# A change to a kernel

A Trainium2 kernel in Tile for eight cores. Each change is traced through the code before it is run; then its result is given, and at the end why.

## The reference

~~~python
import numpy as np
import jax
import jax.numpy as jnp
def _softmax(x, axis=-1):
    return jax.nn.softmax(x, axis=axis)
def _gelu(x):
    return jax.nn.gelu(x, approximate=True)
def _silu(x):
    return jax.nn.silu(x)
def _sigmoid(x):
    return jax.nn.sigmoid(x)
def _layernorm(x, axis=-1, eps=1e-05):
    m = jnp.mean(x, axis=axis, keepdims=True)
    v = jnp.var(x, axis=axis, keepdims=True)
    return (x - m) / jnp.sqrt(v + eps)
def _scatter_add(tgt, idx, src, axis=0):
    return tgt.at[idx].add(src)
def _segment_sum(src, seg, n):
    return jax.ops.segment_sum(src, seg, n)
kernel_name = 'mk_rec_standalone_d1_rec_r8_704400'
def setup_float32(seed: int=0):
    np.random.seed(seed)
    _w = jnp.asarray
    def _rec_inputs():
        import jax
        import jax.numpy as jnp
        _rk = jax.random.key(0)
        r_inputs = -0.00103678 + 1.00048 * jax.random.normal(jax.random.fold_in(_rk, 1), (512, 40, 16), jnp.float32)
        return r_inputs
    r_inputs = _rec_inputs()
    def _L0_rec_setup():
        import jax, jax.numpy as jnp
        import numpy as np
        B, M, D = (256, 40, 16)
        UNITS = [100, 100, 100]
        W_SCALE = 0.05
        key = jax.random.key(0)
        ks = jax.random.split(key, 6)
        inputs = jax.random.normal(ks[0], (B, M, D), dtype=jnp.float32)
        W0 = jax.random.normal(ks[1], (M, M, UNITS[0]), dtype=jnp.float32) * W_SCALE
        W1 = jax.random.normal(ks[2], (M, UNITS[0], UNITS[1]), dtype=jnp.float32) * W_SCALE
        W2 = jax.random.normal(ks[3], (M, UNITS[1], UNITS[2]), dtype=jnp.float32) * W_SCALE
        b0 = jnp.zeros((UNITS[0],), dtype=jnp.float32)
        b1 = jnp.zeros((UNITS[1],), dtype=jnp.float32)
        b2 = jnp.zeros((UNITS[2],), dtype=jnp.float32)
        lin_w = jax.random.normal(ks[4], (sum(UNITS), 1), dtype=jnp.float32) * W_SCALE
        lin_b = jnp.zeros((1,), dtype=jnp.float32)
        return {'inputs': inputs, 'W0': W0, 'W1': W1, 'W2': W2, 'b0': b0, 'b1': b1, 'b2': b2, 'lin_w': lin_w, 'lin_b': lin_b}
    _L0_rec_all = _L0_rec_setup()
    _L0_rec_in = {k: v for k, v in _L0_rec_all.items() if k in ('W0', 'W1', 'W2', 'b0', 'b1', 'b2', 'lin_w', 'lin_b')}
    del _L0_rec_all
    return {'r_inputs': r_inputs, 'L0_rec_W0': _L0_rec_in['W0'], 'L0_rec_W1': _L0_rec_in['W1'], 'L0_rec_W2': _L0_rec_in['W2'], 'L0_rec_b0': _L0_rec_in['b0'], 'L0_rec_b1': _L0_rec_in['b1'], 'L0_rec_b2': _L0_rec_in['b2'], 'L0_rec_lin_w': _L0_rec_in['lin_w'], 'L0_rec_lin_b': _L0_rec_in['lin_b']}
def reference_float32(r_inputs, L0_rec_W0, L0_rec_W1, L0_rec_W2, L0_rec_b0, L0_rec_b1, L0_rec_b2, L0_rec_lin_w, L0_rec_lin_b):
    import jax
    import jax.numpy as jnp
    def _L0_rec_ref(inputs, W0, W1, W2, b0, b1, b2, lin_w, lin_b):
        import jax, jax.numpy as jnp
        import numpy as np
        B, M, D = (256, 40, 16)
        UNITS = [100, 100, 100]
        W_SCALE = 0.05
        Ws = [W0, W1, W2]
        bs = [b0, b1, b2]
        base = inputs
        curr = base
        logit = []
        for Wk, bk in zip(Ws, bs):
            z = jnp.einsum('bid,bjd->bdij', base, curr)
            curr = jnp.einsum('bdij,ijh->bhd', z, Wk) + bk[None, :, None]
            logit.append(curr)
        pooled = jnp.sum(jnp.concatenate(logit, axis=1), axis=-1)
        out = pooled @ lin_w + lin_b
        return out
    y = _L0_rec_ref(r_inputs, L0_rec_W0, L0_rec_W1, L0_rec_W2, L0_rec_b0, L0_rec_b1, L0_rec_b2, L0_rec_lin_w, L0_rec_lin_b)
    return y
_drawn_inputs = setup_float32
def setup_float32(seed=0):
    import zlib
    import numpy as np
    out = dict(_drawn_inputs(seed))
    spreads = {'L0_rec_b0': (0.0, 0.1), 'L0_rec_b1': (0.0, 0.292), 'L0_rec_b2': (0.0, 0.294)}
    factors = {}
    for name, (base, spread) in spreads.items():
        noise = np.random.default_rng([zlib.crc32(name.encode()), seed]).standard_normal(out[name].shape)
        drawn = base * np.exp(spread * noise) if base else spread * noise
        out[name] = jnp.asarray(drawn.astype(out[name].dtype))
    for name, factor in factors.items():
        out[name] = (out[name] * factor).astype(out[name].dtype)
    return out
def setup_inputs():
    return {k: jnp.asarray(v).astype(jnp.bfloat16) for k, v in setup_float32(0).items()}
def reference(**inputs):
    out = reference_float32(**{k: v.astype(jnp.float32) for k, v in inputs.items()})
    return jax.tree.map(lambda v: v.astype(jnp.bfloat16), out)
~~~

## The kernel

This version passes the check below.

~~~python
import numpy as np
import concourse.bass as bass
import concourse.tile as tile
from concourse import mybir
BF16 = mybir.dt.bfloat16
F32 = mybir.dt.float32
MULT = mybir.AluOpType.mult
ADD = mybir.AluOpType.add
COPY = mybir.ActivationFunctionType.Copy
ENG = mybir.EngineType
M = 40
D = 16
H = 100
JL = 13
NC = 8
BK = 5
CH = 8
GR = 24
ROWS = BK * GR
KD = 60
WIN = M + 1
NT = 1024
NG = NC * JL
LC = BK
XROW = 128 - ROWS
KG = [128 if c < LC else ROWS + (c == LC) for c in range(CH)]
KC = [ROWS + (c == LC) for c in range(CH)]
C_ID, C_SEL = KD, KD + H
C_REP = C_SEL + CH * 128
C_END = C_REP + 128
NSEL = M + 1
def input_shard_spec():
    every = ("core_a", "core_b", "hbm")
    return {"r_inputs": (every, None, None), "L0_rec_W2": (every, None, None)}
def _const_table():
    t = np.zeros((H, C_END), np.float32)
    for p in range(H):
        for m in range(KD):
            t[p, m] = float(m % M == p % M)
    for k in range(BK):
        for i in range(GR):
            t[(CH * k + i) % M, C_REP + k * GR + i] = 0.5 if i < CH else 1.0
            for c in range(CH):
                t[CH * k + c, C_SEL + c * 128 + k * GR + i] = 1.0
    for i in range(XROW):
        t[M, C_REP + ROWS + i] = 1.0
        for c in range(LC):
            t[CH * c + i, C_SEL + c * 128 + ROWS + i] = 1.0
    t[M, C_SEL + LC * 128 + ROWS] = 1.0
    t[:H, C_ID:C_SEL] = np.eye(H)
    return t
def _fold_table():
    f = np.zeros((128, 8), np.float32)
    for p in range(128):
        f[p, p // D] = 1.0
    return f
def kernel(tc, ins, outs):
    nc = tc.nc
    x, w0, w1, w2 = ins["r_inputs"], ins["L0_rec_W0"], ins["L0_rec_W1"], ins["L0_rec_W2"]
    b0, b1, b2 = ins["L0_rec_b0"], ins["L0_rec_b1"], ins["L0_rec_b2"]
    lw, lb = ins["L0_rec_lin_w"], ins["L0_rec_lin_b"]
    out = outs[0]
    const_d = nc.inline_tensor(_const_table().astype(mybir.dt.np(BF16)), name="const_c")
    fold_d = nc.inline_tensor(_fold_table(), name="fold_c")
    with tc.sbuf_pool(name="sb", bufs=1) as sb, tc.psum_pool(name="ps", bufs=1) as ps:
        def bank(name):
            return ps.tile([128, 512], F32, name=name, tag="A", bufs=4)
        def pair(name):
            return ps.tile([128, NT], F32, name=name, tag="B", bufs=2)
        vT = sb.tile([M, H], BF16, name="vT")
        row = sb.tile([1, 64], BF16, name="row")
        rows = sb.tile([1, NC, 64], BF16, name="rows")
        w2t = sb.tile([H, 5, H], BF16, name="w2t")
        l2b = sb.tile([H, H], BF16, name="l2b")
        con = sb.tile([128, C_END], BF16, name="con")
        w1t = sb.tile([M, JL, H], BF16, name="w1t")
        xt = sb.tile([128, NT], BF16, name="xt")
        xp = sb.tile([128, NT], BF16, name="xp")
        P = sb.tile([128, CH, NT], BF16, name="P")
        wall = sb.tile([128, NC, H], BF16, name="wall")
        w0n = sb.tile([M, 5, H], BF16, name="w0n")
        w0t = sb.tile([M, 5, H], BF16, name="w0t")
        s0 = sb.tile([M, 5, H], BF16, name="s0")
        gall = sb.tile([128, NC, CH, JL], BF16, name="gall")
        s2 = sb.tile([KD, WIN, JL], BF16, name="s2")
        v2 = sb.tile([H, 1 + KD], BF16, name="v2")
        cs = sb.tile([128, 8, NG], F32, name="cs")
        vq = sb.tile([H, LC, 128], BF16, name="vq")
        R = sb.tile([128, 8], F32, name="R")
        vec = sb.tile([H, 2], BF16, name="vec")
        bt = sb.tile([H, 2], BF16, name="bt")
        lbt = sb.tile([1, 1], BF16, name="lbt")
        fold = sb.tile([128, 8], F32, name="fold")
        with tc.collective(
            replica_groups=[list(range(NC))],
            shared_outs=[vT[:], wall[0:ROWS], gall[0:ROWS], gall[ROWS:128, :, 0:LC, :], rows[:]], sems=4,
        ) as cc, tc.manual_schedule(engines={ENG.PE, ENG.DVE, ENG.Activation, ENG.Pool, ENG.SP}):
            sem_v, sem_w, sem_g, sem_o = cc.sems
            dummy = sb.tile([128, 512], BF16, name="dummy")
            warm = sb.tile([1, 1], F32, name="warm")
            nc.vector.memset(xt[:, 0:512], 1.0)
            nc.vector.memset(dummy[:], 0.0)
            nc.vector.memset(con[:, C_SEL:C_END], 0.0)
            nc.vector.memset(xt[:, 512:NT], 1.0)
            nc.scalar.activation(out=warm[:], in_=dummy[0:1, 0:1], func=COPY)
            pid = nc.scalar.partition_id()
            j0 = (13 * pid - 4 * ((pid + 1) >> 3)).with_bounds(min_val=0, max_val=H - JL)
            nc.sync.dma_start(out=w2t[:], in_=w2[:, :, :].rearrange("k h l -> h k l"))
            nc.sync.dma_start(out=l2b[:], in_=lw[200:300, :].rearrange("l o -> o l").to_broadcast([H, H]))
            xv = x[:, :, :].rearrange("b i d -> i b d")
            def load_x(h):
                nc.sync.dma_start(
                    out=xt[0:M, h * 512:(h + 1) * 512].rearrange("i (b d) -> i b d", d=D),
                    in_=xv[:, h * 32:(h + 1) * 32, :],
                )
            load_x(0)
            nc.sync.dma_start(out=con[0:NSEL, C_SEL:C_END], in_=const_d[0:NSEL, C_SEL:C_END])
            load_x(1)
            nc.scalar.dma_start(out=w1t[:], in_=w1[:, bass.ds(j0, JL), :])
            nc.scalar.dma_start(
                out=w0t[:], in_=w0[:, :, :].rearrange("a (k r) j -> a r k j", r=CH)[:, pid, :, :]
            )
            nc.scalar.dma_start(
                out=w0n[:], in_=w0[:, :, :].rearrange("(k r) a j -> r a k j", r=CH)[pid, :, :, :]
            )
            nc.gpsimd.dma_start(out=con[0:H, 0:C_SEL], in_=const_d[:, 0:C_SEL])
            nc.gpsimd.dma_start(out=vec[:], in_=lw[100:300, :].rearrange("(t h) o -> h (t o)", t=2))
            nc.gpsimd.dma_start(out=wall[ROWS:ROWS + 1, LC, :], in_=b0[:].unsqueeze(0))
            nc.gpsimd.dma_start(
                out=gall[ROWS:ROWS + 1, 0:7, LC, :], in_=lw[0:7 * JL, :].rearrange("(r j) o -> o r j", j=JL)
            )
            nc.gpsimd.dma_start(out=gall[ROWS:ROWS + 1, 7, LC, :], in_=lw[H - JL:H, :].rearrange("j o -> o j"))
            nc.gpsimd.dma_start(out=bt[:, 0:1], in_=b1[:].unsqueeze(1))
            nc.gpsimd.dma_start(out=bt[:, 1:2], in_=b2[:].unsqueeze(1))
            copied = {}
            for c in (6, 7):
                bs = sb.tile([ROWS, NT], BF16, name="bs", tag="bs", bufs=6)
                nc.sync.dma_start(out=bs[:], in_=xt[c:M:CH, :].unsqueeze(1).to_broadcast([BK, GR, NT]))
                copied[c] = bs
            nc.sync.dma_start(out=fold[:], in_=fold_d[:, :])
            nc.sync.dma_start(out=lbt[:], in_=lb[:].unsqueeze(1))
            nc.vector.memset(cs[:, :, 7 * JL:7 * JL + 1], 1.0)
            nc.vector.memset(cs[:, :, 7 * JL + 1:7 * JL + 4], 0.0)
            nc.vector.memset(vq[:], 0.0)
            def fill(n):
                wp = bank("wp")
                for _ in range(n):
                    nc.tensor.matmul(wp[:], lhsT=dummy[:, 0:128], rhs=dummy[:], start=True, stop=True)
            fill(7)
            v5 = sb.tile([H, 5], BF16, name="v5")
            with nc.allow_low_precision("V feeds a bf16 matmul"):
                for k in range(5):
                    junk = sb.tile([H, H], BF16, name="vjunk", tag="vjunk", bufs=2)
                    nc.vector.scalar_tensor_tensor(
                        out=junk[:], in0=w2t[:, k, :], scalar=1.0, in1=l2b[:], op0=MULT, op1=MULT,
                        accum_out=v5[:, k:k + 1],
                    )
            vp = bank("vp")
            nc.tensor.matmul(vp[0:5, 0:H], lhsT=v5[:], rhs=con[0:H, C_ID:C_SEL], start=True, stop=True)
            v5T = sb.tile([5, H], BF16, name="v5T")
            nc.vector.tensor_copy(out=v5T[:], in_=vp[0:5, 0:H])
            inc = cc.remote_dma_broadcast_einops(vT[:], v5T[:], remote_sem=sem_v, repeat="R k h -> S (R k) h")
            wid = con[0:M, 0:KD]
            pieces = dict(copied)
            def spread_half(c, h, dst, lo=C_SEL):
                nc.tensor.matmul(
                    dst, lhsT=con[:, lo + c * 128:lo + (c + 1) * 128], rhs=xt[:, h * 512:(h + 1) * 512],
                    start=True, stop=True,
                )
            def replicate(h):
                xr = bank("xr")
                spread_half(0, h, xr[:], lo=C_REP)
                return xr
            def keep(h, xr):
                nc.vector.tensor_copy(out=xp[:, h * 512:(h + 1) * 512], in_=xr[:])
            def spread(c):
                bp = pair("bp")
                for h in range(2):
                    spread_half(c, h, bp[:, h * 512:(h + 1) * 512])
                pieces[c] = bp
            def evac(c):
                bs = sb.tile([128, NT], BF16, name="bs", tag="bs", bufs=6)
                nc.scalar.activation(out=bs[:], in_=pieces[c][:], func=COPY)
                pieces[c] = bs
            def mult(c, eng=nc.vector):
                n = pieces[c].shape[0]
                eng.tensor_tensor(out=P[0:n, c, :], in0=pieces[c][:], in1=xp[0:n, :], op=MULT)
            def spread_direct(c):
                pieces[c] = [bank("bd"), bank("bd")]
                for h in range(2):
                    spread_half(c, h, pieces[c][h][:])
            def mult_half(c, h, src):
                n = slice(h * 512, (h + 1) * 512)
                nc.vector.tensor_tensor(out=P[:, c, n], in0=src, in1=xp[:, n], op=MULT)
            def spread_in_halves(c):
                bp = pair("bp")
                bs = sb.tile([128, NT], BF16, name="bs", tag="bs", bufs=6)
                pieces[c] = bs
                return bp, bs
            def piece_half(c, h, bp, bs):
                n = slice(h * 512, (h + 1) * 512)
                spread_half(c, h, bp[:, n])
                nc.scalar.activation(out=bs[:, n], in_=bp[:, n], func=COPY)
            w1T = sb.tile([H, JL, KD], BF16, name="w1T")
            def turn_w1(bk, j, n):
                w1p = bank("w1p")
                for o in range(n):
                    nc.tensor.matmul(w1p[0:H, o * KD:(o + 1) * KD], lhsT=w1t[:, j + o, :], rhs=wid, start=True, stop=True)
                dst = w1T[:, j:j + n, :].rearrange("h j k -> h (j k)")
                if bk == 0:
                    nc.scalar.activation(out=dst, in_=w1p[0:H, 0:n * KD], func=COPY)
                else:
                    nc.vector.tensor_copy(out=dst, in_=w1p[0:H, 0:n * KD])
            keep(0, replicate(0))
            first, second = spread_in_halves(0), spread_in_halves(1)
            piece_half(0, 0, *first)
            turn_w1(0, 0, 7)
            turn_w1(1, 7, 6)
            piece_half(1, 0, *second)
            xr1 = replicate(1)
            nc.vector.tensor_copy(out=v2[:, 0:1], in_=vec[:, 0:1])
            nc.gpsimd.tensor_tensor(out=s0[:], in0=w0n[:], in1=w0t[:], op=ADD)
            inc_w = 0
            for k in range(BK):
                for i, n in ((0, min(GR, M - CH * k)), (M - CH * k, GR - M + CH * k)):
                    if n > 0:
                        a, p = (CH * k + i) % M, GR * k + i
                        inc_w += cc.remote_dma_broadcast_einops(
                            wall[p:p + n], s0[a:a + n, k, :], remote_sem=sem_w, repeat="R a j -> S a R j"
                        )
            cc.wait_inc(sem_v, inc, acquire=[vT[:]])
            v2p = bank("v2p")
            nc.tensor.matmul(v2p[0:H, 0:KD], lhsT=vT[:], rhs=wid, start=True, stop=True)
            nc.vector.tensor_copy(out=v2[:, 1:1 + KD], in_=v2p[0:H, 0:KD])
            keep(1, xr1)
            piece_half(0, 1, *first)
            spread_half(1, 1, second[0][:, 512:NT])
            for bk, (j, n) in enumerate(((0, 7), (7, 6))):
                sp = bank("sp")
                spv = sp[0:KD, 0:n * WIN].rearrange("a (j k) -> a j k", k=WIN)
                for o in range(n):
                    nc.tensor.matmul(
                        spv[:, o, :], lhsT=w1T[:, j + o, :], rhs=v2[:, 0:WIN],
                        start=(o == 0), stop=False, skip_group_check=True,
                    )
                nc.tensor.matmul(
                    spv[:, :, 1:WIN], lhsT=v2[:, 1:1 + KD], rhs=w1T[:, j:j + n, 0:M],
                    start=False, stop=True, skip_group_check=True,
                )
                dst = s2[:, :, j:j + n].rearrange("a k j -> a j k")
                if bk == 0:
                    nc.vector.tensor_copy(out=dst, in_=spv)
                else:
                    nc.scalar.activation(out=second[1][:, 512:NT], in_=second[0][:, 512:NT], func=COPY)
                    nc.scalar.activation(out=dst, in_=spv, func=COPY)
            inc_g = 0
            for k in range(BK):
                inc_g += cc.remote_dma_broadcast_einops(
                    gall[GR * k:GR * k + GR].rearrange("a r c j -> a r (c j)"),
                    s2[CH * k:CH * k + GR, 1 + CH * k:1 + CH * k + CH, :].rearrange("a c j -> a (c j)"),
                    remote_sem=sem_g, repeat="R a f -> S a R f",
                )
                if k == 3:
                    mult(1, nc.gpsimd)
            for c in range(LC):
                inc_g += cc.remote_dma_broadcast_einops(
                    gall[ROWS:128, :, c, :], s2[CH * c:CH * c + XROW, 0, :], remote_sem=sem_g,
                    repeat="R i j -> S i R j",
                )
            accC = []
            def layer1(c, first=False, last=False):
                for t in range(8):
                    nc.tensor.matmul(
                        accC[t // 4][:, (t % 4) * H:(t % 4 + 1) * H], lhsT=P[0:KC[c], c, t * 128:(t + 1) * 128],
                        rhs=wall[0:KC[c], c, :], start=(first and t % 4 == 0), stop=last, skip_group_check=True,
                    )
            k0 = sb.tile([1, 1], F32, name="k0")
            for h in range(2):
                mult_half(0, h, pieces[0][:, h * 512:(h + 1) * 512])
            nc.vector.tensor_copy(
                out=vq[:, :, ROWS:128], in_=v2[:, 1:WIN].rearrange("h (c i) -> h c i", i=XROW)
            )
            spread_direct(5)
            for h in range(2):
                mult_half(5, h, pieces[5][h][:])
            for c in (2, 3):
                spread(c)
                evac(c)
            mult(2)
            mult(3, nc.gpsimd)
            cc.wait_inc(sem_w, inc_w, acquire=[wall[0:ROWS]])
            accC += [bank("accC"), bank("accC")]
            layer1(0, first=True)
            spread(4)
            evac(4)
            layer1(5)
            sm = pair("sm")
            for c in range(LC):
                nc.tensor.matmul(sm[:, c:c + 1], lhsT=vq[:, c, :], rhs=bt[:, 0:1], start=True, stop=True)
            nc.tensor.matmul(sm[0:1, 8:9], lhsT=vec[:, 0:1], rhs=bt[:, 0:1], start=True, stop=False)
            nc.tensor.matmul(sm[0:1, 8:9], lhsT=vec[:, 1:2], rhs=bt[:, 1:2], start=False, stop=True)
            layer1(2)
            layer1(1)
            mult(6)
            cc.wait_inc(sem_g, inc_g, acquire=[gall[0:ROWS], gall[ROWS:128, :, 0:LC, :]])
            nc.vector.tensor_copy(out=gall[:, 7, 0:LC, 0], in_=sm[:, 0:LC])
            nc.vector.memset(gall[:, 7, LC:CH, 0:1], 0.0)
            nc.vector.scalar_tensor_tensor(out=k0[:], in0=sm[0:1, 8:9], scalar=float(D), in1=lbt[:], op0=MULT, op1=ADD)
            mult(4)
            mult(7)
            layer1(6)
            layer1(4)
            layer1(3)
            layer1(7, last=True)
            for bk in range(2):
                av = accC[bk][:, 0:4 * H].rearrange("p (t j) -> p t j", j=H)
                nc.scalar.activation(out=cs[:, bk * 4:bk * 4 + 4, 0:7 * JL], in_=av[:, :, 0:7 * JL], func=COPY)
                nc.scalar.activation(out=cs[:, bk * 4:bk * 4 + 4, 7 * JL + 4:NG], in_=av[:, :, 7 * JL:H], func=COPY)
            for t in range(8):
                acc = pair("accG") if t < 2 else bank("accG")
                for c in range(CH):
                    nc.tensor.matmul(
                        acc[:, 0:NG], lhsT=P[0:KG[c], c, t * 128:(t + 1) * 128], rhs=gall[0:KG[c], :, c, :],
                        start=(c == 0), stop=(c == CH - 1),
                    )
                junk = sb.tile([128, NG], F32, name="junk", tag="junk", bufs=2)
                nc.vector.scalar_tensor_tensor(
                    out=junk[:], in0=acc[:, 0:NG], scalar=1.0, in1=cs[:, t, :],
                    op0=MULT, op1=MULT, accum_out=R[:, t:t + 1],
                )
            fin = pair("fin")
            for t in range(8):
                nc.tensor.matmul(fin[0:1, t * 8:(t + 1) * 8], lhsT=R[:, t:t + 1], rhs=fold[:], start=True, stop=True)
            nc.vector.tensor_scalar_add(out=row[:], in0=fin[0:1, 0:64], scalar1=k0[:])
            inc = cc.remote_dma_broadcast_einops(rows[:], row[:], remote_sem=sem_o, repeat="R p f -> S p R f")
            cc.wait_inc(sem_o, inc, acquire=[rows[:]])
        nc.sync.dma_start(out=out[:, :].rearrange("n o -> o n"), in_=rows[:].rearrange("p r f -> p (r f)"))
~~~

## The check

Each version is built for the chip and then run in the instruction-level simulator with its race detector on. The run must end, and the outputs must be finite and agree with the reference within bounds. A version can fail by a data race, a semaphore race, a deadlock, NaN or inf, wrong values, a read of memory that it has not written, or a refusal by the build. The simulator fills memory that was never written with NaN and refuses most reads of bytes that still belong to an earlier tile. Tile gives a tile its slot at its first write; tiles of one tag take their slots in the order in which the code first writes them, while other ready work may be reordered; a deadlock over slots is found when the kernel is built.

## Change 1, to the kernel above

~~~diff
--- before.py
+++ after.py
@@ -11,6 +11,7 @@
 M = 40
 D = 16
 H = 100
+JP = 16
 JL = 13
 NC = 8
 BK = 5
@@ -26,8 +27,11 @@
 KG = [128 if c < LC else ROWS + (c == LC) for c in range(CH)]
 KC = [ROWS + (c == LC) for c in range(CH)]
 C_ID, C_SEL = KD, KD + H
-C_REP = C_SEL + CH * 128
+SPREAD = 4
+C_REP = C_SEL + SPREAD * 128
 C_END = C_REP + 128
+COPIED = (5, 6, 7, 4)
+TWO_ONES = 1.0019378662109375
 NSEL = M + 1
 def input_shard_spec():
     every = ("core_a", "core_b", "hbm")
@@ -40,13 +44,12 @@
     for k in range(BK):
         for i in range(GR):
             t[(CH * k + i) % M, C_REP + k * GR + i] = 0.5 if i < CH else 1.0
-            for c in range(CH):
+            for c in range(SPREAD):
                 t[CH * k + c, C_SEL + c * 128 + k * GR + i] = 1.0
     for i in range(XROW):
         t[M, C_REP + ROWS + i] = 1.0
-        for c in range(LC):
-            t[CH * c + i, C_SEL + c * 128 + ROWS + i] = 1.0
-    t[M, C_SEL + LC * 128 + ROWS] = 1.0
+        for c in range(SPREAD):
+            t[LC * i + c, C_SEL + c * 128 + ROWS + i] = 1.0
     t[:H, C_ID:C_SEL] = np.eye(H)
     return t
 def _fold_table():
@@ -81,8 +84,9 @@
         w0n = sb.tile([M, 5, H], BF16, name="w0n")
         w0t = sb.tile([M, 5, H], BF16, name="w0t")
         s0 = sb.tile([M, 5, H], BF16, name="s0")
-        gall = sb.tile([128, NC, CH, JL], BF16, name="gall")
-        s2 = sb.tile([KD, WIN, JL], BF16, name="s2")
+        gall = sb.tile([128, NC, CH, JP], BF16, name="gall")
+        slin = sb.tile([M, JP], BF16, name="slin")
+        s2 = sb.tile([KD, WIN, JP], BF16, name="s2")
         v2 = sb.tile([H, 1 + KD], BF16, name="v2")
         cs = sb.tile([128, 8, NG], F32, name="cs")
         vq = sb.tile([H, LC, 128], BF16, name="vq")
@@ -98,50 +102,55 @@
             sem_v, sem_w, sem_g, sem_o = cc.sems
             dummy = sb.tile([128, 512], BF16, name="dummy")
             warm = sb.tile([1, 1], F32, name="warm")
-            nc.vector.memset(xt[:, 0:512], 1.0)
             nc.vector.memset(dummy[:], 0.0)
+            nc.vector.memset(xt[:, 0:512].bitcast(F32), TWO_ONES)
             nc.vector.memset(con[:, C_SEL:C_END], 0.0)
-            nc.vector.memset(xt[:, 512:NT], 1.0)
-            nc.scalar.activation(out=warm[:], in_=dummy[0:1, 0:1], func=COPY)
-            pid = nc.scalar.partition_id()
-            j0 = (13 * pid - 4 * ((pid + 1) >> 3)).with_bounds(min_val=0, max_val=H - JL)
+            nc.vector.memset(xt[:, 512:NT].bitcast(F32), TWO_ONES)
+            xv = x[:, :, :].rearrange("b i d -> i b d")
+            def load_x(h, eng):
+                eng.dma_start(
+                    out=xt[0:M, h * 512:(h + 1) * 512].rearrange("i (b d) -> i b d", d=D),
+                    in_=xv[:, h * 32:(h + 1) * 32, :],
+                )
             nc.sync.dma_start(out=w2t[:], in_=w2[:, :, :].rearrange("k h l -> h k l"))
             nc.sync.dma_start(out=l2b[:], in_=lw[200:300, :].rearrange("l o -> o l").to_broadcast([H, H]))
-            xv = x[:, :, :].rearrange("b i d -> i b d")
-            def load_x(h):
-                nc.sync.dma_start(
-                    out=xt[0:M, h * 512:(h + 1) * 512].rearrange("i (b d) -> i b d", d=D),
-                    in_=xv[:, h * 32:(h + 1) * 32, :],
-                )
-            load_x(0)
-            nc.sync.dma_start(out=con[0:NSEL, C_SEL:C_END], in_=const_d[0:NSEL, C_SEL:C_END])
-            load_x(1)
-            nc.scalar.dma_start(out=w1t[:], in_=w1[:, bass.ds(j0, JL), :])
-            nc.scalar.dma_start(
+            load_x(0, nc.scalar)
+            nc.scalar.activation(out=warm[:], in_=dummy[0:1, 0:1], func=COPY)
+            pid = nc.sync.partition_id()
+            j0 = (13 * pid - 4 * ((pid + 1) >> 3)).with_bounds(min_val=0, max_val=H - JL)
+            nc.sync.dma_start(out=w1t[:], in_=w1[:, bass.ds(j0, JL), :])
+            nc.sync.dma_start(
                 out=w0t[:], in_=w0[:, :, :].rearrange("a (k r) j -> a r k j", r=CH)[:, pid, :, :]
             )
-            nc.scalar.dma_start(
+            nc.sync.dma_start(
                 out=w0n[:], in_=w0[:, :, :].rearrange("(k r) a j -> r a k j", r=CH)[pid, :, :, :]
             )
+            nc.scalar.dma_start(out=con[0:NSEL, C_SEL:C_END], in_=const_d[0:NSEL, C_SEL:C_END])
+            load_x(1, nc.scalar)
             nc.gpsimd.dma_start(out=con[0:H, 0:C_SEL], in_=const_d[:, 0:C_SEL])
             nc.gpsimd.dma_start(out=vec[:], in_=lw[100:300, :].rearrange("(t h) o -> h (t o)", t=2))
             nc.gpsimd.dma_start(out=wall[ROWS:ROWS + 1, LC, :], in_=b0[:].unsqueeze(0))
             nc.gpsimd.dma_start(
-                out=gall[ROWS:ROWS + 1, 0:7, LC, :], in_=lw[0:7 * JL, :].rearrange("(r j) o -> o r j", j=JL)
-            )
-            nc.gpsimd.dma_start(out=gall[ROWS:ROWS + 1, 7, LC, :], in_=lw[H - JL:H, :].rearrange("j o -> o j"))
+                out=gall[ROWS:ROWS + 1, 0:7, LC, 0:JL], in_=lw[0:7 * JL, :].rearrange("(r j) o -> o r j", j=JL)
+            )
+            nc.gpsimd.dma_start(out=gall[ROWS:ROWS + 1, 7, LC, 0:JL], in_=lw[H - JL:H, :].rearrange("j o -> o j"))
             nc.gpsimd.dma_start(out=bt[:, 0:1], in_=b1[:].unsqueeze(1))
             nc.gpsimd.dma_start(out=bt[:, 1:2], in_=b2[:].unsqueeze(1))
             copied = {}
-            for c in (6, 7):
-                bs = sb.tile([ROWS, NT], BF16, name="bs", tag="bs", bufs=6)
+            for c in COPIED:
+                bs = sb.tile([ROWS, NT], BF16, name="bs", tag="bs", bufs=CH)
                 nc.sync.dma_start(out=bs[:], in_=xt[c:M:CH, :].unsqueeze(1).to_broadcast([BK, GR, NT]))
                 copied[c] = bs
+                if c < LC:
+                    nc.sync.dma_start(out=P[ROWS:128, c, :], in_=xt[c:M:LC, :])
             nc.sync.dma_start(out=fold[:], in_=fold_d[:, :])
             nc.sync.dma_start(out=lbt[:], in_=lb[:].unsqueeze(1))
+            nc.vector.memset(P[96:128, LC, :].bitcast(F32), TWO_ONES)
+            nc.vector.memset(s2[:], 0.0)
+            nc.vector.memset(slin[:], 0.0)
+            nc.vector.memset(vq[:], 0.0)
             nc.vector.memset(cs[:, :, 7 * JL:7 * JL + 1], 1.0)
             nc.vector.memset(cs[:, :, 7 * JL + 1:7 * JL + 4], 0.0)
-            nc.vector.memset(vq[:], 0.0)
             def fill(n):
                 wp = bank("wp")
                 for _ in range(n):
@@ -179,7 +188,7 @@
                     spread_half(c, h, bp[:, h * 512:(h + 1) * 512])
                 pieces[c] = bp
             def evac(c):
-                bs = sb.tile([128, NT], BF16, name="bs", tag="bs", bufs=6)
+                bs = sb.tile([128, NT], BF16, name="bs", tag="bs", bufs=CH)
                 nc.scalar.activation(out=bs[:], in_=pieces[c][:], func=COPY)
                 pieces[c] = bs
             def mult(c, eng=nc.vector):
@@ -194,7 +203,7 @@
                 nc.vector.tensor_tensor(out=P[:, c, n], in0=src, in1=xp[:, n], op=MULT)
             def spread_in_halves(c):
                 bp = pair("bp")
-                bs = sb.tile([128, NT], BF16, name="bs", tag="bs", bufs=6)
+                bs = sb.tile([128, NT], BF16, name="bs", tag="bs", bufs=CH)
                 pieces[c] = bs
                 return bp, bs
             def piece_half(c, h, bp, bs):
@@ -207,19 +216,15 @@
                 for o in range(n):
                     nc.tensor.matmul(w1p[0:H, o * KD:(o + 1) * KD], lhsT=w1t[:, j + o, :], rhs=wid, start=True, stop=True)
                 dst = w1T[:, j:j + n, :].rearrange("h j k -> h (j k)")
-                if bk == 0:
-                    nc.scalar.activation(out=dst, in_=w1p[0:H, 0:n * KD], func=COPY)
-                else:
-                    nc.vector.tensor_copy(out=dst, in_=w1p[0:H, 0:n * KD])
+                nc.scalar.activation(out=dst, in_=w1p[0:H, 0:n * KD], func=COPY)
             keep(0, replicate(0))
-            first, second = spread_in_halves(0), spread_in_halves(1)
+            first = spread_in_halves(0)
             piece_half(0, 0, *first)
             turn_w1(0, 0, 7)
             turn_w1(1, 7, 6)
-            piece_half(1, 0, *second)
             xr1 = replicate(1)
             nc.vector.tensor_copy(out=v2[:, 0:1], in_=vec[:, 0:1])
-            nc.gpsimd.tensor_tensor(out=s0[:], in0=w0n[:], in1=w0t[:], op=ADD)
+            nc.vector.tensor_tensor(out=s0[:], in0=w0n[:], in1=w0t[:], op=ADD)
             inc_w = 0
             for k in range(BK):
                 for i, n in ((0, min(GR, M - CH * k)), (M - CH * k, GR - M + CH * k)):
@@ -228,13 +233,16 @@
                         inc_w += cc.remote_dma_broadcast_einops(
                             wall[p:p + n], s0[a:a + n, k, :], remote_sem=sem_w, repeat="R a j -> S a R j"
                         )
+            mult_half(0, 0, pieces[0][:, 0:512])
             cc.wait_inc(sem_v, inc, acquire=[vT[:]])
             v2p = bank("v2p")
             nc.tensor.matmul(v2p[0:H, 0:KD], lhsT=vT[:], rhs=wid, start=True, stop=True)
             nc.vector.tensor_copy(out=v2[:, 1:1 + KD], in_=v2p[0:H, 0:KD])
             keep(1, xr1)
             piece_half(0, 1, *first)
-            spread_half(1, 1, second[0][:, 512:NT])
+            spread(1)
+            evac(1)
+            mult_half(0, 1, pieces[0][:, 512:NT])
             for bk, (j, n) in enumerate(((0, 7), (7, 6))):
                 sp = bank("sp")
                 spv = sp[0:KD, 0:n * WIN].rearrange("a (j k) -> a j k", k=WIN)
@@ -251,8 +259,8 @@
                 if bk == 0:
                     nc.vector.tensor_copy(out=dst, in_=spv)
                 else:
-                    nc.scalar.activation(out=second[1][:, 512:NT], in_=second[0][:, 512:NT], func=COPY)
                     nc.scalar.activation(out=dst, in_=spv, func=COPY)
+            nc.vector.tensor_copy(out=slin[:, 0:JL], in_=s2[0:M, 0, 0:JL])
             inc_g = 0
             for k in range(BK):
                 inc_g += cc.remote_dma_broadcast_einops(
@@ -261,12 +269,11 @@
                     remote_sem=sem_g, repeat="R a f -> S a R f",
                 )
                 if k == 3:
-                    mult(1, nc.gpsimd)
-            for c in range(LC):
-                inc_g += cc.remote_dma_broadcast_einops(
-                    gall[ROWS:128, :, c, :], s2[CH * c:CH * c + XROW, 0, :], remote_sem=sem_g,
-                    repeat="R i j -> S i R j",
-                )
+                    mult(5, nc.gpsimd)
+            inc_g += cc.remote_dma_broadcast_einops(
+                gall[ROWS:128, :, 0:LC, :], slin[:].rearrange_multi_partition("(i c) j -> i c j", c=LC),
+                remote_sem=sem_g, repeat="R i c j -> S i R c j",
+            )
             accC = []
             def layer1(c, first=False, last=False):
                 for t in range(8):
@@ -275,43 +282,37 @@
                         rhs=wall[0:KC[c], c, :], start=(first and t % 4 == 0), stop=last, skip_group_check=True,
                     )
             k0 = sb.tile([1, 1], F32, name="k0")
-            for h in range(2):
-                mult_half(0, h, pieces[0][:, h * 512:(h + 1) * 512])
-            nc.vector.tensor_copy(
-                out=vq[:, :, ROWS:128], in_=v2[:, 1:WIN].rearrange("h (c i) -> h c i", i=XROW)
-            )
-            spread_direct(5)
-            for h in range(2):
-                mult_half(5, h, pieces[5][h][:])
             for c in (2, 3):
                 spread(c)
                 evac(c)
+            mult(1)
+            nc.vector.tensor_copy(
+                out=vq[:, :, ROWS:128], in_=v2[:, 1:WIN].rearrange("h (i c) -> h c i", c=LC)
+            )
+            mult(6)
             mult(2)
-            mult(3, nc.gpsimd)
+            mult(7)
             cc.wait_inc(sem_w, inc_w, acquire=[wall[0:ROWS]])
             accC += [bank("accC"), bank("accC")]
             layer1(0, first=True)
-            spread(4)
-            evac(4)
-            layer1(5)
+            layer1(1)
+            layer1(6)
             sm = pair("sm")
             for c in range(LC):
                 nc.tensor.matmul(sm[:, c:c + 1], lhsT=vq[:, c, :], rhs=bt[:, 0:1], start=True, stop=True)
             nc.tensor.matmul(sm[0:1, 8:9], lhsT=vec[:, 0:1], rhs=bt[:, 0:1], start=True, stop=False)
             nc.tensor.matmul(sm[0:1, 8:9], lhsT=vec[:, 1:2], rhs=bt[:, 1:2], start=False, stop=True)
             layer1(2)
-            layer1(1)
-            mult(6)
             cc.wait_inc(sem_g, inc_g, acquire=[gall[0:ROWS], gall[ROWS:128, :, 0:LC, :]])
+            mult(3)
             nc.vector.tensor_copy(out=gall[:, 7, 0:LC, 0], in_=sm[:, 0:LC])
             nc.vector.memset(gall[:, 7, LC:CH, 0:1], 0.0)
             nc.vector.scalar_tensor_tensor(out=k0[:], in0=sm[0:1, 8:9], scalar=float(D), in1=lbt[:], op0=MULT, op1=ADD)
             mult(4)
-            mult(7)
-            layer1(6)
-            layer1(4)
+            layer1(5)
+            layer1(7)
             layer1(3)
-            layer1(7, last=True)
+            layer1(4, last=True)
             for bk in range(2):
                 av = accC[bk][:, 0:4 * H].rearrange("p (t j) -> p t j", j=H)
                 nc.scalar.activation(out=cs[:, bk * 4:bk * 4 + 4, 0:7 * JL], in_=av[:, :, 0:7 * JL], func=COPY)
@@ -320,7 +321,7 @@
                 acc = pair("accG") if t < 2 else bank("accG")
                 for c in range(CH):
                     nc.tensor.matmul(
-                        acc[:, 0:NG], lhsT=P[0:KG[c], c, t * 128:(t + 1) * 128], rhs=gall[0:KG[c], :, c, :],
+                        acc[:, 0:NG], lhsT=P[0:KG[c], c, t * 128:(t + 1) * 128], rhs=gall[0:KG[c], :, c, 0:JL],
                         start=(c == 0), stop=(c == CH - 1),
                     )
                 junk = sb.tile([128, NG], F32, name="junk", tag="junk", bufs=2)
~~~

### Trace

1. Hunks, in order.
   - Constants: `JP = 16`, `SPREAD = 4`, `C_REP = C_SEL + SPREAD * 128`, `COPIED`, `TWO_ONES`.
   - `_const_table`: four selectors instead of eight, and linear rows select `LC * i + c`.
   - Tiles: `gall` and `s2` padded to JP; new `slin`.
   - Start: memsets through `bitcast(F32)`; x and con loads on scalar; pid and w0/w1 loads on sync.
   - Copies: four `bs` broadcasts, `bs` bufs=CH, a DMA into `P[ROWS:128, 4]`; memsets of `P[96:128, 5]`, `s2` and `slin`.
   - Middle: piece 1 uses `spread`/`evac`, `turn_w1` only on scalar, s0 add on vector, `mult_half(0, ...)` earlier.
   - Sends: five linear sends become one from `slin`; Pool runs `mult(5)`.
   - End: `mult`/`layer1` reordered, vq regrouped, accG reads `0:JL`.

2. Constants. bf16 1.0 is 0x3F80, so two are 0x3F803F80 = 1 + 16256/2^23 = 1 + 127/65536 = 1.0019378662109375. That equals `TWO_ONES` exactly. `xt[:, 0:512]` becomes 256 fp32 words, and P's slice 512. Rows 40 to 127 of xt remain ones, since `load_x` writes `xt[0:M]` only.

3. Selector columns. C_SEL is 160, C_REP 672, C_END 800. `spread_half` is called with c = 0, 1, 2, 3 and with `lo=C_REP`, c = 0. Is a selector for c = 4..7 still used? `pieces = dict(copied)` supplies those, and no spread of them remains. All 128 rows of con from C_SEL are zeroed before rows 0 to 40 are loaded, so the K=128 matmul reads no unwritten row.

4. Linear rows, c = 0..3. P[120+i, c] is x[5i+c] times xp row 120+i, which is 1 from `t[M, C_REP + ROWS + i]`. For i=0, c=3 this is x[3]; i=7, c=3 is x[38]. For c=4, `P[ROWS:128, 4, :]` receives `xt[4:40:5]`, rows 4, 9, ..., 39: eight rows into eight partitions. The sent slin rows, "(i c) j" with c=5, carry the same 5i+c. vq uses "h (i c) -> h c i" over v2[:, 1:41], 40 = 8·5, the same map. The five c values cover 0..39 once each, so the sum is unchanged.

5. Piece 5. The former selector column set row 120 to one. Now who writes P[120, 5]? `nc.vector.memset(P[96:128, LC, :].bitcast(F32), TWO_ONES)` writes 96 to 127, then `mult(5, nc.gpsimd)` overwrites 0 to 119, since its bs has 120 rows. The memset precedes it in the text and overlaps partitions 96 to 119, so the dependency is tracked across DVE and Pool. KC[5] = KG[5] = 121 reads row 120 as ones, against b0 in wall and lw in `gall[120, :, 5, 0:JL]`. Start partition 96 is a quadrant start.

6. Pieces 4, 6, 7. KC[4]=120 and KG[4]=128; `mult(4)` writes 0 to 119 and the DMA 120 to 127. For 6 and 7 both K values are 120. No unwritten row of P is read.

7. Padding. Are columns 13 to 15 of the sent bytes written? `memset(s2[:], 0.0)` and `memset(slin[:], 0.0)` precede all copies. s2 copies cover j 0..6 and 7..12. A square send has 8·16 = 128 elements on both sides: s2 columns 1+8k to 8+8k, for k=4 33 to 40, within WIN=41; rows 32 to 55, within 60. accG reads only `0:JL`; NG=104 columns remain.

8. The slin send. `slin[:].rearrange_multi_partition("(i c) j -> i c j", c=LC)` puts a partition step in dim 1: i steps five partitions, c one. The Trainium skill (DMA: Bandwidth & Descriptors) warns that an SBUF-side access pattern whose later dim steps whole partitions runs but mis-addresses, reading further along the same partition. Would that happen here? If the pattern went straight to a plain DMA, i=0, c=1 would read bytes after slin's 32-byte row in partition 0. The operand is however made by a method named for several partitions, and is given to `remote_dma_broadcast_einops`, which generates its own remote transfers. How it lowers that source (one per c, or descriptors per row) is not among the printed lines. Shapes agree: source [8, 5, 16], destination `gall[120:128, :, 0:5, :]` = [8, 8, 5, 16] as i R c j. Left open as the main risk, not a finding.

9. Semaphore accounting. `inc_g` adds five square sends and one linear send, from returned counts; one `wait_inc(sem_g, inc_g, ...)` acquires exactly those two regions. The removed sends took their increments with them. sem_v, sem_w and sem_o are untouched.

10. PSUM tag A, four slots, by first write: wp, vp, xr0, w1p0, w1p1, xr1, v2p, sp0, sp1, accC0, accC1, six accG. xr1 waits for vp (read by v5T copy); v2p for an early tile already read; accC0 and accC1 for xr1 and v2p at the latest, both read by DVE before the sp copies. Removing `bd` shortens the sequence. accG at t=4 onward needs accC, which scalar reads before the accG loop. No cycle.

11. Tag B, two slots: bp0, bp1, bp2, bp3, sm, accG0, accG1, fin. bp2 waits for bp0's second `piece_half` copy, bp3 for `evac(1)`; both stand earlier on scalar and depend on earlier PE work. sm waits for `evac(2)`. accG1 waits for sm's readers, the gall copy and k0 on DVE, which precede the first accG reduction there. This closes.

12. Tag bs: copies 5, 6, 7, 4, then 0, 1, 2, 3 make eight tiles in eight slots; nothing is reused. Growth is 2·2 KiB over six slots, plus small padding, far from 208 KiB.

13. Queue order. Scalar: `load_x(0)` waits on memset xt, con waits on its memset, `load_x(1)` on the second memset, all early on DVE. Sync: w0t/w0n stand before the broadcast copies, so the s0 add on DVE is not behind them. `pid` and `j0` are now created and used on sync only. DVE: `mult_half(0, 0)` needs `keep(0)` and the scalar copy of piece 0; neither needs sem_v. `mult_half(0, 1)` follows `keep(1)` and `piece_half(0, 1)`. vT is sent before any engine waits on sem_v.

14. Accumulation. layer1 order is 0, 1, 6, 2, 5, 7, 3, 4: each c once, `first` on 0 with start at t = 0 and 4, `last` on 4. Each P[c] product stands before its layer1, `mult(5)` in the send loop and `mult(3)`, `mult(4)` after the sem_g wait. No engine ahead of a product waits on that product's own layer1.

15. Forecast: selectors, rows, padding, slots and waits all agree. The riskiest new access is the two-partition-dim slin source; `rearrange_multi_partition` requests that addressing explicitly and its shape matches the destination, but its lowering is unseen, which leaves wrong values or a refusal as the residual. A pass is expected.

Verdict before the run: it passes the check (chance of passing: 71 in 100).

### Result

The version passed the check.

## Why change 1 passed

A near version gave wrong values:

~~~text
AssertionError: relative error 3.974153e-01 > 2e-2
assert 0.3974152514868835 < 0.02
~~~

From that version to this one:

~~~diff
--- before.py
+++ after.py
@@ -50,5 +50,5 @@
         t[M, C_REP + ROWS + i] = 1.0
         for c in range(SPREAD):
-            t[CH * c + i, C_SEL + c * 128 + ROWS + i] = 1.0
+            t[LC * i + c, C_SEL + c * 128 + ROWS + i] = 1.0
     t[:H, C_ID:C_SEL] = np.eye(H)
     return t
~~~

It could most easily have broken in the linear term, where four places must agree on which x row sits on partition `120 + i` of piece c. Three of them use 5i + c. The send regroups `slin` as `"(i c) j -> i c j"` with `c=LC`. The bias operand regroups `v2` as `"h (i c) -> h c i"`. Piece 4 takes `in_=xt[c:M:LC, :]`, rows 4, 9, ..., 39. The accumulation then pairs `P` and `gall` partition by partition.

The fourth place is the selector table for pieces 0 to 3. Here it reads `t[LC * i + c, C_SEL + c * 128 + ROWS + i]`, so partition 123 of piece 2 gets x[17], and slin row 17 is what lands beside it in `gall`.

The near version differs only there: `t[CH * c + i, ...]` would give x[19] on that partition. The values stay finite and every byte is written, so the run ends with relative error 3.974153e-01 against 2e-2. The rule comes from the code: a contraction is right only if both operands order their rows alike. The quadratic rows 0 to 119 do not depend on that line. `XROW` is 8 and `LC` is 5, so the five c values cover rows 0 to 39 once.

The trace in hindsight. The forecast was right. Step 4 decided it: it worked out 5i + c for the selector, the strided DMA, slin and vq, which is exactly the agreement the near version breaks. Recounted: `TWO_ONES` is 1 + 127/65536; the con columns are 160, 672 and 800; the eight `bs` tiles fill eight slots; sm takes bp2's slot.

Step 8 rested on left-out lines, the lowering of `rearrange_multi_partition` and of the remote broadcast. The pass settles, for the simulator, that this source gives the intended rows; how it lowers on a chip was not run. Step 5's memset of row 120 and step 7's padding are consistent with the pass.

To carry over. When a change reorders the rows of a contraction by stride, compute one middle (i, c) entry through every producer of both operands, including constant selector tables and rows written by a separate DMA.
